# A change to a kernel

A Trainium2 kernel in raw Bass. Each change is traced through the code before it is run; then its result is given, and at the end why.

## The inputs

From the reference program:

~~~python
kernel_name = 'mk_metaformer_d1_conv_nhwc256_08bf8b'
~~~

The reference program's inputs, by name, type and shape:

~~~text
x: float32 [8, 64, 64, 256]
L0_conv_mask_h: float32 [8, 64, 64]
L0_conv_mask_w: float32 [8, 64, 64]
L0_conv_Wq: float32 [256, 256]
L0_conv_bq: float32 [256]
L0_conv_Wk: float32 [256, 256]
L0_conv_bk: float32 [256]
L0_conv_Wv: float32 [256, 256]
L0_conv_bv: float32 [256]
L0_conv_Wlepe: float32 [5, 5, 1, 256]
L0_conv_blepe: float32 [256]
L0_conv_Wo: float32 [256, 256]
L0_conv_bo: float32 [256]
L0_ffn_gate_w: float32 [256, 8]
L0_ffn_gate_b: float32 [8]
L0_ffn_w1: float32 [8, 256, 1024]
L0_ffn_b1: float32 [8, 1024]
L0_ffn_w2: float32 [8, 1024, 256]
L0_ffn_b2: float32 [8, 256]
~~~

## The kernel

This version passes the check below. Parts that the changes do not touch are left out, as marked.

~~~python
import math
from contextlib import ExitStack
import numpy as np
import concourse.bass as bass
from concourse import mybir
from concourse.alu_op_type import AluOpType as ALU
F32 = mybir.dt.float32
I32 = mybir.dt.int32
U32 = mybir.dt.uint32
ACT = mybir.ActivationFunctionType
AX_X = mybir.AxisListType.X
P = 128
HEADS = 8
KEY_DIM = 32
VCOLS = KEY_DIM + 1
LINES = 4
PAD = 2
TAPS = 25
CREDIT = 2
CHUNK = 512
FLT_MAX = 3.4028234663852886e38
NO_TOKEN = 1 << 20
class Step:
    def __init__(self, half, par, inside):
        self.half, self.par, self.inside = half, par, inside
    def plus(self, off):
        total = self.par + off
        return Step(self.half + total // 2, total % 2, self.inside)
    @property
    def index(self):
        return self.half * 2 + self.par
    def valid(self, count):
        return self.inside or 0 <= self.index < count
def run_steps(eng, first, last, lo, hi, emit, before_loop):
    for s in range(first, lo):
        emit(Step(s // 2, s % 2, False))
    before_loop(eng)
    with eng.Fori(lo // 2, hi // 2) as half:
        for par in range(2):
            emit(Step(half, par, True))
    for s in range(hi, last + 1):
        emit(Step(s // 2, s % 2, False))
def done(n):
    return n + (1 + CREDIT)
def freed(n, buffers):
    return n + (1 + CREDIT - buffers)
def metaformer_kernel(nc, x, mask_h, mask_w, wqT, bq, wkT, bk, wvT, bv, wlepe, blepe, woT, bo,
                      gate_w, gate_b, w1, b1, w2, b2, out):
    IMGS, H, W, C = x.shape
# ... lines 50 to 52 left out
    KC = C // P
    DC = P // HEADS
    STEPS = H // LINES
    ST = LINES * W
    TT = ST // P
    CAP = math.ceil(1.25 * TOK / E)
    CHUNKS = CAP // CHUNK
    SLOTS = E * CAP
    FB = F // P
    CT = CHUNK // P
    PW = W + 2 * PAD
    VROW = HEADS * VCOLS
    RT = IMG_TOK // P
    SCALING = float(KEY_DIM) ** -0.5
    assert H == W == 64 and C == 256 and CAP % (2 * CHUNK) == 0 and E % 2 == 0
    LO, HI = 2, 12
# ... lines 69 to 74 left out
    with ExitStack() as ctx:
        def sb(name, shape, dt=F32):
            return ctx.enter_context(nc.sbuf_tensor(name, shape, dt))
        def sem(name):
            return ctx.enter_context(nc.semaphore(name))
        q_img = sb("q_img", [P, KC, IMG_TOK])
        k_img = sb("k_img", [P, KC, IMG_TOK])
        v_pad = sb("v_pad", [P, KC, H + 2 * PAD, PW])
        lepe = sb("lepe", [P, KC, H, W])
        q_st = sb("q_st", [P, 2, KC, ST])
        k_st = sb("k_st", [P, 2, KC, ST])
        v_st = sb("v_st", [P, 2, TT, VCOLS, HEADS])
        sc_sb = sb("sc_sb", [P, 4 * LINES, 64])
        ex_sb = sb("ex_sb", [P, 4 * LINES, 64])
        exT_sb = sb("exT_sb", [P, 8, P])
        mx_sb = sb("mx_sb", [P, 16])
        rec_sb = sb("rec_sb", [P, 16])
        v1_st = sb("v1_st", [P, 2, TT, VCOLS, HEADS])
        x_in = sb("x_in", [P, 2, TT, C])
# ... lines 94 to 96 left out
        o2 = sb("o2", [P, 2, TT, C])
        x_r, hn = x_in, xn
        x2_st = sb("x2_st", [P, 2, TT, C])
        hT_sb = sb("hT_sb", [P, KC, ST])
        lg_st = sb("lg_st", [P, 2, TT, E])
        masks = sb("masks", [P, 2, 4, 64])
# ... lines 103 to 106 left out
        bk_sb = sb("bk_sb", [P, KC])
        bv_sb = sb("bv_sb", [P, C])
        bo_sb = sb("bo_sb", [P, C])
        wl_sb = sb("wl_sb", [P, KC, TAPS])
        bl_sb = sb("bl_sb", [P, KC])
# ... lines 112 to 114 left out
        stat = sb("stat", [P, 2, 4, 6])
        mv = sb("mv", [P, 2, 4, 2])
        veps = sb("veps", [P, 2, 4])
        rstd = sb("rstd", [P, 2, 4])
        half = sb("half", [P, 4])
# ... lines 120 to 130 left out
        CN = CT * C
        xg = [v_flat[:, n * CN:(n + 1) * CN].rearrange("p (i c) -> p i c", i=CT) for n in range(2)]
# ... lines 133 to 155 left out
        r_tot = sb("r_tot", [P, E])
        r_base = sb("r_base", [P, E])
        r_first = sb("r_first", [P, E])
        ps_s = ctx.enter_context(nc.psum_tensor("ps_s", [P, 2, 512], F32))
        ps_t = ctx.enter_context(nc.psum_tensor("ps_t", [P, 1024], F32))
        ps_p = [ctx.enter_context(nc.psum_tensor(f"ps_p{n}", [P, 512], F32)) for n in range(4)]
        ps_o = ps_t[:, :].rearrange("p (t n) -> p t n", t=TT)[:, :, 0:VROW].rearrange(
# ... lines 163 to 168 stand in the diff
        v_load = [sem(f"v_load{n}") for n in range(2)]
        xr_load = [sem(f"xr_load{n}") for n in range(2)]
# ... lines 171 to 189 stand in the diff
        r_free = sem("r_free")
        rl_load, r_chain, r_exp, r_pe, r_ready, r_scattered = (
            sem(n) for n in ("rl_load", "r_chain", "r_exp", "r_pe", "r_ready", "r_scattered"))
        w_load = [sem(f"w_load{n}") for n in range(2)]
# ... lines 194 to 203 stand in the diff
        CLEAR_DMAS = math.ceil((SLOTS + 2 * CHUNK) / P / RT)
        block = ctx.enter_context(nc.Block())
        def settle(eng):
            eng.sem_inc(passed, 1)
        def st_of(b, s):
            return b * STEPS + s.index
        def half_of(b, s):
            return b * (STEPS // 2) + s.half
        def tokens_rows(dram, b, s):
            return dram[bass.ds(b * IMG_TOK + s.index * ST, ST), :].rearrange("(t p) c -> p t c", p=P)
        def tokens_cols(dram, b, s, s2):
            img = dram[bass.ds(b * IMG_TOK, IMG_TOK), :].rearrange("(h w) c -> h w c", w=W)
            cols = img[:, bass.ds(s.index * LINES, LINES), :].rearrange("h (t s2) c -> h t s2 c", s2=2)
            return cols[:, :, s2, :]
        @block.sync
        def _(sp):
            for dst, src in ((wq_sb, wqT), (wk_sb, wkT), (wv_sb, wvT), (wo_sb, woT), (gw_sb, gate_w)):
                sp.dma_start(dst[:, :, :], src.rearrange("(c p) n -> p c n", p=P)).then_inc(consts, 16)
# ... lines 222 to 224 left out
            for dst, src in ((bv_sb, bv), (bo_sb, bo), (gb_sb, gate_b)):
                sp.dma_start(dst[:, :], src.partition_broadcast(P)).then_inc(consts, 16)
            sp.dma_start(wl_sb[:, :, :], wlepe.rearrange("(c p) k -> p c k", p=P)).then_inc(consts, 16)
# ... lines 228 to 233 left out
            for n in range(2):
                sp.sem_inc(v1_stored[n], 16)
                sp.sem_inc(qk_stored[n], 32)
                sp.sem_inc(x2_stored[n], 64)
                sp.sem_inc(lg_stored[n], 32)
            with sp.Fori(0, IMGS) as b:
                def phase1(s):
                    q = s.plus(3)
                    if q.valid(STEPS):
                        sp.wait_ge(xn_ready, freed(st_of(b, q), 2))
                        sp.dma_start(x_in[:, q.par], tokens_rows(x_t, b, q)).then_inc(x_load[q.par], 16)
                    q = s.plus(1)
                    if q.valid(STEPS):
                        if not q.inside and q.index == 0:
                            sp.wait_ge(staged, b * (2 * STEPS) + CREDIT)
                        cols = bass.ds(q.index * ST, ST)
                        sp.wait_ge(q_sb, done(st_of(b, q)))
                        sp.dma_start(q_img[:, :, cols], q_st[:, q.par]).then_inc(qk_stored[q.par], 16)
                        sp.wait_ge(k_sb, done(st_of(b, q)))
                        settle(sp)
                        sp.dma_start(k_img[:, :, cols], k_st[:, q.par]).then_inc(qk_stored[q.par], 16)
                    if s.valid(STEPS):
                        sp.wait_ge(o_sb, done(b * (2 * STEPS) + s.index))
                        sp.dma_start(tokens_rows(v1_t, b, s),
                                     v1_st[:, s.par].rearrange("p t d n -> p t (d n)")).then_inc(v1_stored[s.par], 16)
# ... lines 259 to 262 left out
                def phase2(s):
                    q = s.plus(1)
                    if q.valid(STEPS):
                        sp.wait_ge(o_ready, freed(b * (2 * STEPS) + (q.index + STEPS), 2))
                        for s2 in range(2):
                            sp.dma_start(v_st[64 * s2:64 * s2 + 64, q.par].rearrange("p t d n -> p t (d n)"),
                                         tokens_cols(v1_t, b, q, s2)).then_inc(v_load[q.par], 16)
                    if s.valid(STEPS):
                        sp.wait_ge(x2_ready, freed(st_of(b, s), 2))
                        for s2 in range(2):
                            sp.dma_start(x_r[64 * s2:64 * s2 + 64, s.par], tokens_cols(x_t, b, s, s2)
                                         ).then_inc(xr_load[s.par], 16)
                    q = s.plus(-1)
                    if q.valid(STEPS):
                        sp.wait_ge(x2_ready, done(st_of(b, q)))
                        for s2 in range(2):
                            for dram in (x2_t, out_t):
                                sp.dma_start(tokens_cols(dram, b, q, s2), x2_st[64 * s2:64 * s2 + 64, q.par]
                                             ).then_inc(x2_stored[q.par], 16)
                    q = s.plus(-2)
                    if q.valid(STEPS):
                        sp.wait_ge(lg_ready, done(st_of(b, q)))
                        for s2 in range(2):
                            sp.dma_start(tokens_cols(lg_t, b, q, s2), lg_st[64 * s2:64 * s2 + 64, q.par]
                                         ).then_inc(lg_stored[q.par], 16)
# ... lines 288 to 295 left out
            def weights(e, par):
                for dst, src in ((w1_sb[par], w1_rows[bass.ds(e * C, C), :]),
                                 (w2_sb[par], w2_rows[bass.ds(e * F, F), :])):
                    sp.dma_start(dst, src.rearrange("(c p) n -> p c n", p=P)).then_inc(w_load[par], 16)
                sp.dma_start(b1_sb[par], b1[:, bass.ds(e * FB, FB)]).then_inc(w_load[par], 16)
# ... lines 301 to 320 left out
            with sp.Fori(0, E // 2 - 1) as pair:
                for epar in range(2):
                    tokens_of_expert(pair, epar)
                    sp.wait_ge(y_taken, pair * (2 * CHUNKS) + ((epar + 1) * CHUNKS + CREDIT))
                    settle(sp)
# ... lines 326 to 330 left out
            for n in range(2):
                sp.wait_ge(x2_stored[n], 32 * IMGS * STEPS + 64)
                sp.wait_ge(scattered[n], 16 * CT * (E * CHUNKS // 2))
        @block.tensor
        def _(pe):
            for s_ in (xT_ready, q_ready, k_ready, v_ready, vT_ready, s_ready, eT_ready, o_ready,
                       oT_ready, y_ready, hT_ready, g_ready, fT_ready, f_ready):
                pe.sem_inc(s_, CREDIT)
            pe.sem_inc(h_ready, CREDIT)
# ... lines 340 to 346 stand in the diff
                            i, e = a // 2, a % 2
                            rows = slice(32 * a, 32 * a + 32)
                            line = slice(64 * r, 64 * r + 64)
                            col = 256 * c + 64 * r
                            last = nc.tensor.matmul(ps_s[64 * e:64 * e + 64, i, col:col + 64],
                                                    q_st[rows, par, c, line], k_st[rows, par, c, line],
                                                    start=True, stop=True)
                last.then_inc(s_ready, 1)
            def weights_T(g):
                pe.wait_ge(e_ready, done(g))
                pe.wait_ge(o_sb, freed(g, 1))
                for k in range(8):
                    ic, rp_ = k // 2, k % 2
                    src = ex_sb[:, LINES * ic + 2 * rp_:LINES * ic + 2 * rp_ + 2, :].rearrange("p r k -> p (r k)")
                    last = nc.tensor.transpose(ps_t[:, P * k:P * k + P], src, ident[:, :])
                last.then_inc(eT_ready, 1)
            def values(g, par):
                pe.wait_ge(eT_sb, done(g))
                settle(pe)
                for t in range(TT):
                    for c in range(KC):
                        for i in range(2):
                            for e in range(2):
                                for r in range(2):
                                    n = 4 * c + 2 * i + e
                                    rows = slice(64 * r, 64 * r + 64)
# ... lines 373 to 375 left out
                last.then_inc(o_ready, 1)
            with pe.Fori(0, IMGS) as b:
                def phase1(s):
# ... lines 379 to 381 left out
                    if s.valid(STEPS):
                        pe.wait_ge(q_sb, done(st_of(b, s)))
                        pe.wait_ge(k_sb, done(st_of(b, s)))
                        scores(g, s.par)
                    if q.valid(STEPS):
                        pe.wait_ge(xn_ready, done(n))
                        pe.wait_ge(vT_sb, freed(n, 1))
# ... lines 389 to 392 left out
                        last.then_inc(xT_ready, 1)
                        pe.wait_ge(xnT_sb_ready, done(n))
# ... lines 395 to 422 left out
                def phase2(s):
# ... lines 424 to 447 left out
                    if q.valid(STEPS):
# ... lines 449 to 454 left out
                        last.then_inc(hT_ready, 1)
                    if s.valid(STEPS):
                        pe.wait_ge(v_load[s.par], half_of(b, s) * 32 + 32)
                        values(g, s.par)
                    if q.valid(STEPS):
                        pe.wait_ge(hT_done, done(st_of(b, q)))
                        pe.wait_ge(lg_ready, freed(st_of(b, q), 1))
# ... lines 462 to 470 left out
                nc.tensor.matmul(ps_p[1][:, 0:E], ones[:, :], r_tot[:, :], start=True, stop=True).then_inc(r_pe, 1)
                pe.wait_ge(r_chain, (b + 1) * R_CHAIN)
            def transposes(n):
                pe.wait_ge(fn_ready, done(n))
                pe.wait_ge(fT_done, freed(n, 1))
# ... lines 476 to 479 left out
                last.then_inc(fT_ready, 1)
            transposes(0)
            with pe.Fori(0, E // 2) as pair:
                for par in range(2):
                    pe.wait_ge(w_load[par], pair * 64 + 64)
                    settle(pe)
                    with pe.Fori(0, CHUNKS) as j:
                        n = pair * (2 * CHUNKS) + (j + par * CHUNKS)
                        pe.wait_ge(fT_done, done(n))
                        for f in range(FB):
                            pe.wait_ge(relu_done, n * FB + (f + 1))
# ... lines 491 to 493 left out
                            last.then_inc(h_ready, 1)
                        pe.wait_ge(y_taken, freed(n, 1))
                        for i in range(CT):
                            if i == 2:
                                transposes(n + 1)
                            for f in range(FB):
                                if i == 0:
                                    pe.wait_ge(relu_done, n * FB + (f + 1 + CREDIT))
                                last = nc.tensor.matmul(ps_t[:, C * i:C * i + C], hm_sb[:, f, P * i:P * i + P],
                                                        w2_sb[par][:, f, :], start=(f == 0), stop=(f == FB - 1))
# ... lines 504 to 513 stand in the diff
                nc.scalar.activation(ex_sb[:, :, :], sc_sb[:, :, :], ACT.Exp).then_inc(e_ready, 1)
            def take_weights_T(g):
                act.wait_ge(eT_ready, done(g))
                act.wait_ge(o_ready, freed(g, 1))
# ... lines 518 to 524 stand in the diff
                    n = st_of(b, q)
                    if q.valid(STEPS):
                        act.wait_ge(xT_ready, done(n))
                        act.wait_ge(v_ready, freed(n, 1))
                        nc.scalar.activation(xnT[:, :, :].rearrange("p c t -> p (c t)"), ps_p[0][:, :], ACT.Copy
                                             ).then_inc(xnT_sb_ready, 1)
                    if s.valid(STEPS):
                        exps(g)
                    if q.valid(STEPS):
                        act.wait_ge(q_ready, done(n))
                        act.wait_ge(qk_stored[q.par], half_of(b, q) * 32 + 32)
                        act.wait_ge(s_ready, freed(b * (2 * STEPS) + q.index, 2))
                        for c in range(KC):
# ... lines 538 to 543 stand in the diff
                        act.wait_ge(vT_ready, done(n))
                        rows = bass.ds(q.index * LINES + PAD, LINES)
                        nc.scalar.activation(v_pad[:, :, rows, PAD:PAD + W],
                                             ps_p[0][:, :].rearrange("p (c r w) -> p c r w", c=KC, w=W),
                                             ACT.Copy).then_inc(vT_sb, 1)
                run_steps(act, -1, STEPS - 1, LO, HI, phase1, settle)
                def phase2(s):
                    g = b * (2 * STEPS) + (s.index + STEPS)
                    if s.valid(STEPS):
                        exps(g)
                        take_weights_T(g)
                    q = s.plus(-2)
                    if q.valid(STEPS):
                        act.wait_ge(hT_ready, done(st_of(b, q)))
                        act.wait_ge(g_ready, freed(st_of(b, q), 1))
                        nc.scalar.activation(hT_sb[:, :, :].rearrange("p c t -> p (c t)"), ps_p[2][:, :], ACT.Copy
                                             ).then_inc(hT_done, 1)
# ... lines 561 to 563 left out
            def take_fT(n):
                act.wait_ge(fT_ready, done(n))
                for c in range(KC):
                    last = nc.scalar.activation(fT_sb[:, c, :], ps_p[c][:, :], ACT.Copy)
                last.then_inc(fT_done, 1)
            take_fT(0)
            with act.Fori(0, E // 2) as pair:
                for par in range(2):
                    act.wait_ge(w_load[par], pair * 64 + 64)
                    settle(act)
                    with act.Fori(0, CHUNKS) as j:
                        n = pair * (2 * CHUNKS) + (j + par * CHUNKS)
                        act.wait_ge(f_ready, freed(n, 1))
                        for f in range(FB):
                            act.wait_ge(h_ready, n * FB + (f + 1 + CREDIT))
                            nc.scalar.activation(hm_sb[:, f, :], ps_s[:, f % 2, :], ACT.Relu,
                                                 bias=b1_sb[par][:, f:f + 1]).then_inc(relu_done, 1)
                        take_fT(n + 1)
# ... lines 582 to 591 stand in the diff
            nc.vector.memset(r_reset[:, :, 1:RT], 1.0)
            nc.vector.memset(r_reset[:, :, 0], 0.0)
            nc.vector.memset(r_cum[:, :, 0], 0.0)
            nc.vector.memset(v_st[:, :, :, :, :], 1.0)
# ... lines 596 to 642 stand in the diff
            def centred(dst, src, sp_, tiles, ready):
                for t in range(tiles):
                    last = nc.vector.tensor_scalar(dst[:, t, :], src[:, t, :], mv[:, sp_, t, 0:1],
                                                   rstd[:, sp_, t:t + 1], ALU.subtract, ALU.mult)
                last.then_inc(ready, 1)
            def route(b):
                count = [0]
                def link(ins):
                    count[0] += 1
                    ins.then_inc(r_chain, 1)
                    dve.wait_ge(r_chain, b * R_CHAIN + count[0])
# ... lines 654 to 679 left out
                link(v.tensor_tensor(r_run[:, :], ps_p[1][:, 0:E], r_run[:, :], ALU.add))
                link(v.tensor_tensor(r_pos[:, :, :], r_pos[:, :, :],
                                     r_base[:, :].unsqueeze(2).broadcast_to([P, E, RT]), ALU.add))
                link(v.tensor_scalar(r_big[:, :, :], r_pos[:, :, :], float(CAP), float(NO_TOKEN),
                                     ALU.is_gt, ALU.mult))
                link(v.tensor_tensor(r_pos[:, :, :], r_pos[:, :, :],
                                     r_first[:, :].unsqueeze(2).broadcast_to([P, E, RT]), ALU.add))
                link(v.tensor_tensor(r_pos[:, :, :], r_pos[:, :, :], r_big[:, :, :], ALU.add))
                link(v.tensor_tensor(r_pos[:, :, :], r_pos[:, :, :], r_oh[:, :, :], ALU.mult))
                link(v.tensor_reduce(r_slot[:, :], r_pos[:, :, :].rearrange("p e t -> p t e"), AX_X, ALU.add))
                dve.wait_ge(r_free, b + 1)
                link(v.tensor_scalar(r_slot_i[:, :], r_slot[:, :], -1.0, None, ALU.add))
                link(v.tensor_copy(r_pair[:, :, 0], r_tok[:, :]))
# ... lines 693 to 727 stand in the diff
                            bv_sb[:, :].unsqueeze(1).broadcast_to([P, TT, C]), ALU.add).then_inc(v_sb, 1)
                    taps(1)
                    q = s.plus(2)
# ... lines 731 to 816 stand in the diff
                    settle(dve)
                    with dve.Fori(0, CHUNKS // 2) as jj:
                        for par in range(2):
                            h = pair * CHUNKS + (jj + epar * (CHUNKS // 2))
                            n = h * 2 + par
                            prepare((n + 1, h + par), 1 - par)
                            dve.wait_ge(yo_free, freed(n, 2))
                            nc.vector.tensor_copy(tok_s[:, par], tok_g[:, par, :, 0])
                            nc.vector.tensor_copy(prob_s[:, par].unsqueeze(2), tok_g[:, par, :, 1:2].bitcast(F32)
                                                  ).then_inc(tok_taken, 1)
                            dve.wait_ge(f_ready, done(n))
                            nc.vector.tensor_tensor(
                                y_sb, ps_t[:, :].rearrange("p (i c) -> p i c", i=CT),
                                b2_sb[epar].unsqueeze(1).broadcast_to([P, CT, C]), ALU.add).then_inc(y_taken, 1)
# ... lines 831 to 841 stand in the diff
                            link(nc.vector.tensor_tensor(r_sb, r_sb, m_sb, ALU.mult))
                            link(nc.vector.tensor_scalar(m_sb, y_sb, 0.0, 0.0, ALU.mult, ALU.is_equal))
# ... lines 844 to 849 stand in the diff
            pool.sem_inc(yo_free, CREDIT)
            pool.sem_inc(r_free, 1)
            nc.gpsimd.memset(ident[:, :], 0.0).then_inc(made, 1)
            nc.gpsimd.iota(r_pair[:, :, :], pattern=[[0, 2 * RT]], base=NO_TOKEN, channel_multiplier=0
                           ).then_inc(r_ready, 1)
            pool.wait_ge(made, 3)
            nc.gpsimd.affine_select(out=ident[:, :], in_=ident[:, :], compare_op=ALU.not_equal, fill=1.0,
                                    base=0, pattern=[[-1, P]], channel_multiplier=1).then_inc(made, 1)
            nc.gpsimd.affine_select(out=upper[:, :], in_=ones[:, :], compare_op=ALU.is_gt, fill=0.0,
                                    base=0, pattern=[[1, P]], channel_multiplier=-1).then_inc(made, 1)
            nc.gpsimd.iota(r_slot_i[:, :], pattern=[[1, RT]], base=0, channel_multiplier=RT).then_inc(r_ready, 1)
            nc.gpsimd.iota(tok_g[:, 0, 0:CT, 0:2], pattern=[[CAP, E]], base=0, channel_multiplier=0
# ... lines 862 to 866 left out
            rows = (SLOTS + 2 * CHUNK) // P
# ... lines 868 to 873 left out
            def inverse_deviation(k, tiles, seen, n, eps, eps_sem, out_sem):
# ... lines 875 to 879 left out
                nc.gpsimd.tensor_tensor(rstd[:, k, 0:tiles], veps[:, k, 0:tiles], half[:, 0:tiles], ALU.pow
                                        ).then_inc(out_sem, 1)
            with pool.Fori(0, IMGS) as b:
                def phase1(s):
                    q = s.plus(2)
                    if q.valid(STEPS):
                        inverse_deviation(0, TT, stat1, st_of(b, q), 1e-6, eps1, rstd1)
                run_steps(pool, -2, STEPS - 3, LO, HI, phase1, settle)
                for n in range(2):
                    pool.wait_ge(qk_stored[n], b * (16 * STEPS) + (16 * STEPS + 32))
                    settle(pool)
                def phase2(s):
                    q = s.plus(1)
                    if q.valid(STEPS):
                        pool.wait_ge(s_ready, freed(b * (2 * STEPS) + (q.index + STEPS), 2))
                        settle(pool)
                        cols = bass.ds(q.index * LINES, LINES)
                        for dst, src in ((q_st, q_img), (k_st, k_img)):
                            nc.gpsimd.tensor_copy(
                                dst[:, q.par].rearrange("p c (w h) -> p c w h", h=H),
                                src[:, :, :].rearrange("p c (h w) -> p c w h", w=W)[:, :, cols, :]
                            ).then_inc(staged, 1)
                    if s.valid(STEPS):
                        pool.wait_ge(xr_load[s.par], half_of(b, s) * 32 + 32)
                        nc.gpsimd.tensor_tensor(x_r[:, s.par], x_r[:, s.par],
                                                bo_sb[:, :].unsqueeze(1).broadcast_to([P, TT, C]), ALU.add
                                                ).then_inc(xb_ready, 1)
                    q = s.plus(-1)
                    if q.valid(STEPS):
                        inverse_deviation(1, TT, stat2, st_of(b, q), 1e-5, eps2, rstd2)
# ... lines 910 to 968 left out
def kernel(x, L0_conv_mask_h, L0_conv_mask_w, L0_conv_Wq, L0_conv_bq, L0_conv_Wk, L0_conv_bk, L0_conv_Wv,
# ... lines 970 to 973 left out
    def rows(a):
        return np.ascontiguousarray(a)
# ... lines 976 to 1003 left out
~~~

## The check

Each version is built for the chip and then run in the instruction-level simulator with its race detector on. The run must end, and the outputs must be finite and agree with the reference within bounds. A version can fail by a data race, a semaphore race, a deadlock, NaN or inf, wrong values, a read of memory that it has not written, or a refusal by the build. The simulator fills memory that was never written with NaN and refuses most reads of bytes that still belong to an earlier tile.

## Change 1, to the kernel above

~~~diff
--- before.py
+++ after.py
@@ -163,6 +163,7 @@
             "p t (n d) -> p t n d", n=HEADS)
         consts = sem("consts_loaded")
         made = sem("constants_made")
+        bk_scaled = sem("bk_scaled")
         x_load = [sem(f"x_load{n}") for n in range(2)]
         qk_stored = [sem(f"qk_stored{n}") for n in range(2)]
         v1_stored = [sem(f"v1_stored{n}") for n in range(2)]
@@ -171,19 +172,18 @@
         x2_stored = [sem(f"x2_stored{n}") for n in range(2)]
         lg_stored = [sem(f"lg_stored{n}") for n in range(2)]
         stat1, eps1, rstd1, xn_ready = sem("stat1"), sem("eps1"), sem("rstd1"), sem("xn_ready")
-        st_c = sem("stats_chain")
         xT_ready, xnT_sb_ready = sem("xT_ready"), sem("xnT_sb_ready")
         q_ready, k_ready, v_ready = sem("q_ready"), sem("k_ready"), sem("v_ready")
         q_sb, k_sb, v_sb = sem("q_sb"), sem("k_sb"), sem("v_sb")
         vT_ready, vT_sb = sem("vT_ready"), sem("vT_sb")
-        tap0, tap1 = sem("taps_chunk0"), sem("taps_chunk1")
-        s_ready, sm_done, mx_done, sub_done = sem("s_ready"), sem("sm_done"), sem("mx_done"), sem("sub_done")
+        conv_done = sem("conv_done")
+        chain = sem("vector_chain")
+        s_ready, sub_done = sem("s_ready"), sem("sub_done")
         e_ready, eT_ready, eT_sb = sem("e_ready"), sem("eT_ready"), sem("eT_sb")
-        o_ready, rec_done, o_sb = sem("o_ready"), sem("rec_done"), sem("o_sb")
+        o_ready, o_sb = sem("o_ready"), sem("o_sb")
         staged, xb_ready = sem("staged"), sem("xb_ready")
         oT_ready, oT_done, y_ready, x2_ready = sem("oT_ready"), sem("oT_done"), sem("y_ready"), sem("x2_ready")
         stat2, eps2, rstd2, hn_ready = sem("stat2"), sem("eps2"), sem("rstd2"), sem("hn_ready")
-        st_c2 = sem("stats_chain2")
         hT_ready, hT_done, g_ready, lg_ready = sem("hT_ready"), sem("hT_done"), sem("g_ready"), sem("lg_ready")
         passed = sem("passed")
         table_cleared = sem("table_cleared")
@@ -194,10 +194,10 @@
         tok_load = [sem(f"tok_load{n}") for n in range(2)]
         gathered = [sem(f"gathered{n}") for n in range(2)]
         scattered = [sem(f"scattered{n}") for n in range(2)]
-        f_stat, f_aggr, f_eps, f_rstd, fn_ready = (sem(n) for n in ("f_stat", "f_aggr", "f_eps", "f_rstd", "fn_ready"))
+        f_aggr, f_eps, f_rstd, fn_ready = (sem(n) for n in ("f_aggr", "f_eps", "f_rstd", "fn_ready"))
         tok_taken, yo_free = sem("tok_taken"), sem("yo_free")
-        fT_ready, fT_done, h_ready, relu_done, f_ready, y_taken, y_chain, yo_ready = (
-            sem(n) for n in ("fT_ready", "fT_done", "h_ready", "relu_done", "f_ready", "y_taken", "y_chain", "yo_ready"))
+        fT_ready, fT_done, h_ready, relu_done, f_ready, y_taken, yo_ready = (
+            sem(n) for n in ("fT_ready", "fT_done", "h_ready", "relu_done", "f_ready", "y_taken", "yo_ready"))
         CONST_DMAS = 5 + 3 + 3 + 1 + 8
         R_TOTALS = 7 + (E - 1) + 3
         R_CHAIN = R_TOTALS + 12
@@ -340,7 +340,7 @@
             pe.wait_ge(consts, 16 * CONST_DMAS)
             pe.wait_ge(made, 5)
             def scores(g, par):
-                pe.wait_ge(sm_done, freed(g, 1))
+                pe.wait_ge(sub_done, freed(g, 1))
                 for c in range(KC):
                     for r in range(LINES):
                         for a in range(4):
@@ -504,10 +504,11 @@
                         last.then_inc(f_ready, 1)
         @block.scalar
         def _(act):
-            for s_ in (xnT_sb_ready, q_sb, vT_sb, e_ready, eT_sb, hT_done, fT_done, relu_done):
+            for s_ in (xnT_sb_ready, q_sb, k_sb, vT_sb, e_ready, eT_sb, hT_done, fT_done, relu_done):
                 act.sem_inc(s_, CREDIT)
             act.wait_ge(consts, 16 * CONST_DMAS)
             act.wait_ge(made, 5)
+            act.wait_ge(bk_scaled, 1)
             def exps(g):
                 act.wait_ge(sub_done, done(g))
                 act.wait_ge(eT_ready, freed(g, 1))
@@ -518,7 +519,7 @@
                 nc.scalar.activation(exT_sb[:, :, :].rearrange("p k q -> p (k q)"), ps_t[:, :], ACT.Copy
                                      ).then_inc(eT_sb, 1)
             with act.Fori(0, IMGS) as b:
-                act.wait_ge(tap1, b * (TAPS * STEPS // 2) + 1)
+                act.wait_ge(conv_done, b + 1)
                 def phase1(s):
                     g = b * (2 * STEPS) + s.index
                     q = s.plus(1)
@@ -538,6 +539,11 @@
                             last = nc.scalar.activation(q_st[:, q.par, c, :], ps_p[1][:, ST * c:ST * c + ST],
                                                         ACT.Identity, bias=bq_sb[:, c:c + 1])
                         last.then_inc(q_sb, 1)
+                        act.wait_ge(k_ready, done(n))
+                        for c in range(KC):
+                            last = nc.scalar.activation(k_st[:, q.par, c, :], ps_p[2][:, ST * c:ST * c + ST],
+                                                        ACT.Identity, bias=bk_sb[:, c:c + 1], scale=SCALING)
+                        last.then_inc(k_sb, 1)
                     if s.valid(STEPS):
                         take_weights_T(g)
                     if q.valid(STEPS):
@@ -582,10 +588,10 @@
         @block.vector
         def _(dve):
             nc.disable_value_cache = True
-            for s_ in (stat1, xn_ready, k_sb, v_sb, sm_done, mx_done, sub_done, rec_done, o_sb,
+            for s_ in (stat1, xn_ready, v_sb, sub_done, o_sb,
                        oT_done, x2_ready, stat2, hn_ready, lg_ready, fn_ready, y_taken, yo_ready, tok_taken):
                 dve.sem_inc(s_, CREDIT)
-            dve.sem_inc(tap1, 1)
+            dve.sem_inc(conv_done, 1)
             nc.vector.memset(ones[:, :], 1.0).then_inc(made, 1)
             nc.vector.memset(r_run[:, :], 0.0)
             nc.vector.memset(half[:, :], -0.5)
@@ -596,47 +602,70 @@
             nc.vector.memset(v1_st[:, :, :, :, :], 1.0)
             nc.vector.memset(v_pad[:, :, :, :], 0.0).then_inc(made, 1)
             dve.wait_ge(consts, 16 * CONST_DMAS)
+            nc.vector.tensor_scalar(bk_sb[:, :], bk_sb[:, :], SCALING, None, ALU.mult).then_inc(bk_scaled, 1)
             dve.wait_ge(made, 5)
             dve.wait_ge(r_ready, 5)
             dve.wait_ge(table_cleared, 16 * CLEAR_DMAS)
-            def soft1(g, m):
+            links = [0]
+            def linked():
+                links[0] += 1
+                return links[0]
+            def chain_restarts():
+                if links[0]:
+                    dve.wait_ge(chain, links[0])
+                    dve.sem_clear(chain)
+                links[0] = 0
+            def soft1(g, m, taps):
                 dve.wait_ge(s_ready, done(g))
-                dve.wait_ge(e_ready, freed(g, 1))
                 nc.vector.tensor_tensor(
                     sc_sb[:, :, :].rearrange("p (a r) k -> p a r k", r=LINES),
                     ps_s[:, :, :].rearrange("p i (c r k) -> p (i c) r k", c=KC, k=64),
-                    masks[:, m, :, :].unsqueeze(2).broadcast_to([P, 4, LINES, 64]), ALU.add).then_inc(sm_done, 1)
-                dve.wait_ge(sm_done, done(g))
-                nc.vector.tensor_reduce(mx_sb[:, :], sc_sb[:, :, :], AX_X, ALU.max).then_inc(mx_done, 1)
-                dve.wait_ge(mx_done, done(g))
+                    masks[:, m, :, :].unsqueeze(2).broadcast_to([P, 4, LINES, 64]), ALU.add).then_inc(chain, 1)
+                masked = linked()
+                taps(1)
+                dve.wait_ge(chain, masked)
+                nc.vector.tensor_reduce(mx_sb[:, :], sc_sb[:, :, :], AX_X, ALU.max).then_inc(chain, 1)
+                greatest = linked()
+                taps(1)
+                dve.wait_ge(chain, greatest)
                 nc.vector.tensor_tensor(sc_sb[:, :, :], sc_sb[:, :, :],
                                         mx_sb[:, :].unsqueeze(2).broadcast_to([P, 16, 64]), ALU.subtract
                                         ).then_inc(sub_done, 1)
-            def normalised(g, dst):
+            def normalised(g, dst, taps):
                 dve.wait_ge(o_ready, done(g))
                 nc.vector.reciprocal(rec_sb[:, :].rearrange("p (t n) -> p t n", t=TT), ps_o[:, :, :, KEY_DIM]
-                                     ).then_inc(rec_done, 1)
-                dve.wait_ge(rec_done, done(g))
+                                     ).then_inc(chain, 1)
+                inverted = linked()
+                taps(1)
+                dve.wait_ge(chain, inverted)
                 nc.vector.tensor_tensor(
                     dst, ps_o[:, :, :, 0:KEY_DIM],
                     rec_sb[:, :].rearrange("p (t n) -> p t n", t=TT).unsqueeze(3).broadcast_to(
                         [P, TT, HEADS, KEY_DIM]), ALU.mult).then_inc(o_sb, 1)
-            def conv(cnt, c, chain, rows, cols, out_view, first, last_):
-                for k in range(first, last_):
-                    src = v_pad[:, c, rows(k // 5), cols(k % 5)]
-                    if k == 0:
-                        nc.vector.tensor_scalar(out_view, src, wl_sb[:, c, 0:1], bl_sb[:, c:c + 1],
-                                                ALU.mult, ALU.add).then_inc(chain, 1)
-                    else:
-                        dve.wait_ge(chain, cnt + k)
-                        nc.vector.scalar_tensor_tensor(out_view, src, wl_sb[:, c, k:k + 1], out_view,
-                                                       ALU.mult, ALU.add).then_inc(chain, 1)
-            def stats(src, sp_, tiles, n, st_sem, out_sem):
+            def convolution(c, window, out_view, first, count):
+                at = [first, 0]
+                def taps(k):
+                    for tap in range(at[0], min(at[0] + k, first + count)):
+                        src = v_pad[:, c, window(tap // 5, tap % 5)[0], window(tap // 5, tap % 5)[1]]
+                        if at[1]:
+                            dve.wait_ge(chain, at[1])
+                        if tap == 0:
+                            nc.vector.tensor_scalar(out_view, src, wl_sb[:, c, 0:1], bl_sb[:, c:c + 1],
+                                                    ALU.mult, ALU.add).then_inc(chain, 1)
+                        else:
+                            nc.vector.scalar_tensor_tensor(out_view, src, wl_sb[:, c, tap:tap + 1], out_view,
+                                                           ALU.mult, ALU.add).then_inc(chain, 1)
+                        at[:] = tap + 1, linked()
+                return taps
+            def no_taps(k):
+                pass
+            def stats(src, sp_, tiles, out_sem, taps):
                 for t in range(tiles):
                     last = nc.vector.bn_stats(stat[:, sp_, t, :], src[:, t, :])
-                last.then_inc(st_sem, 1)
-                dve.wait_ge(st_sem, n + 1)
-                settle(dve)
+                last.then_inc(chain, 1)
+                counted = linked()
+                taps(1)
+                dve.wait_ge(chain, counted)
                 for t in range(tiles):
                     last = nc.vector.bn_aggr(mv[:, sp_, t, :], stat[:, sp_, t, :])
                 last.then_inc(out_sem, 1)
@@ -693,35 +722,25 @@
                 link(v.tensor_copy(r_pair[:, :, 1:2].bitcast(F32), r_mx[:, :].unsqueeze(2)))
                 link(v.tensor_scalar(r_tok[:, :], r_tok[:, :], float(IMG_TOK), None, ALU.add))
                 assert count[0] == R_CHAIN
-            SPLIT = (0, 4, 8, 13), (13, 17, 21, 25)
+            PAIRS = STEPS // 2
             with dve.Fori(0, IMGS) as b:
                 def phase1(s):
                     g = b * (2 * STEPS) + s.index
-                    def taps(k):
-                        j = s.half - 1
-                        if not (s.inside or 0 <= j < STEPS // 2):
-                            return
-                        if k == 0 and s.par == 0:
-                            top = s.half * 2 if (s.inside or s.half < STEPS // 2) else STEPS - 1
-                            dve.wait_ge(vT_sb, done(b * STEPS + top))
-                        conv(b * (TAPS * STEPS // 2) + j * TAPS, 0, tap0,
-                             lambda kh: bass.ds(j * (2 * LINES) + kh, 2 * LINES), lambda kw: slice(kw, kw + W),
-                             lepe[:, 0, bass.ds(j * (2 * LINES), 2 * LINES), :], SPLIT[s.par][k], SPLIT[s.par][k + 1])
-                    if s.valid(STEPS):
-                        soft1(g, 0)
-                    taps(0)
+                    taps = no_taps
+                    j = s.half - 1
+                    if 0 <= j < PAIRS:
+                        if s.par == 0:
+                            dve.wait_ge(vT_sb, done(b * STEPS + min(2 * s.half, STEPS - 1)))
+                        taps = convolution(
+                            0, lambda kh, kw: (slice(2 * LINES * j + kh, 2 * LINES * (j + 1) + kh), slice(kw, kw + W)),
+                            lepe[:, 0, 2 * LINES * j:2 * LINES * (j + 1), :], (0, 13)[s.par], (13, 12)[s.par])
+                    if s.valid(STEPS):
+                        soft1(g, 0, taps)
+                    taps(1)
                     q = s.plus(1)
                     n = st_of(b, q)
                     if q.valid(STEPS):
-                        dve.wait_ge(k_ready, done(n))
-                        dve.wait_ge(qk_stored[q.par], half_of(b, q) * 32 + 32)
-                        dve.wait_ge(s_ready, freed(b * (2 * STEPS) + q.index, 2))
-                        for c in range(KC):
-                            last = nc.vector.tensor_scalar(k_st[:, q.par, c, :], ps_p[2][:, ST * c:ST * c + ST],
-                                                           bk_sb[:, c:c + 1], SCALING, ALU.add, ALU.mult)
-                        last.then_inc(k_sb, 1)
                         dve.wait_ge(v_ready, done(n))
-                        dve.wait_ge(o_ready, freed(b * (2 * STEPS) + q.index, 2))
                         nc.vector.tensor_tensor(
                             v_st[:, q.par, :, 0:KEY_DIM, :].rearrange("p t d n -> p t (d n)"),
                             ps_p[3][:, :].rearrange("p (t c) -> p t c", t=TT),
@@ -731,86 +750,80 @@
                     n = st_of(b, q)
                     if q.valid(STEPS):
                         dve.wait_ge(x_load[q.par], half_of(b, q) * 16 + 16)
-                        stats(x_in[:, q.par], 0, TT, n, st_c, stat1)
+                        stats(x_in[:, q.par], 0, TT, stat1, taps)
+                        taps(3)
                         dve.wait_ge(rstd1, n + 1)
-                        dve.wait_ge(xT_ready, freed(n, 2))
                         centred(xn[:, q.par], x_in[:, q.par], 0, TT, xn_ready)
-                    taps(2)
-                    if s.valid(STEPS):
+                    if s.valid(STEPS):
+                        taps(4)
                         dve.wait_ge(v1_stored[s.par], half_of(b, s) * 16 + 16)
-                        normalised(g, v1_st[:, s.par, :, 0:KEY_DIM, :].rearrange("p t d n -> p t n d"))
-                run_steps(dve, -2, STEPS + 1, LO, HI, phase1, settle)
+                        normalised(g, v1_st[:, s.par, :, 0:KEY_DIM, :].rearrange("p t d n -> p t n d"), taps)
+                    taps(TAPS)
+                    chain_restarts()
+                for s in range(-2, STEPS + 2):
+                    phase1(Step(s // 2, s % 2, False))
                 def phase2(s):
                     g = b * (2 * STEPS) + (s.index + STEPS)
-                    def taps(k):
-                        j = s.half + s.par
-                        if not (s.inside or 0 <= j < STEPS // 2):
-                            return
-                        cols = j * (2 * LINES)
-                        sp_ = SPLIT[1 - s.par]
-                        conv(b * (TAPS * STEPS // 2) + (j * TAPS + 1), 1, tap1,
-                             lambda kh: slice(kh, kh + H), lambda kw: bass.ds(cols + kw, 2 * LINES),
-                             lepe[:, 1, :, bass.ds(cols, 2 * LINES)], sp_[k], sp_[k + 1])
-                    if s.valid(STEPS):
-                        soft1(g, 1)
+                    taps = no_taps
+                    j = s.half + s.par
+                    if 0 <= j < PAIRS:
+                        taps = convolution(
+                            1, lambda kh, kw: (slice(kh, kh + H), slice(2 * LINES * j + kw, 2 * LINES * (j + 1) + kw)),
+                            lepe[:, 1, :, 2 * LINES * j:2 * LINES * (j + 1)], (13, 0)[s.par], (12, 13)[s.par])
+                    if s.valid(STEPS):
+                        soft1(g, 1, taps)
+                    taps(1)
                     q = s.plus(-1)
                     n = st_of(b, q)
                     if q.valid(STEPS):
                         dve.wait_ge(oT_ready, done(n))
-                        dve.wait_ge(y_ready, freed(n, 1))
-                        dve.wait_ge(tap0, (b + 1) * (TAPS * STEPS // 2))
-                        dve.wait_ge(tap1, b * (TAPS * STEPS // 2) + (q.half * TAPS + (TAPS + 1)))
-                        cols = bass.ds(q.index * LINES, LINES)
+                        cols = slice(q.index * LINES, q.index * LINES + LINES)
                         for c in range(KC):
                             last = nc.vector.tensor_tensor(
                                 oT_sb[:, c, :].rearrange("p (w h) -> p w h", h=H),
                                 ps_p[0][:, ST * c:ST * c + ST].rearrange("p (w h) -> p w h", h=H),
                                 lepe[:, c, :, cols].rearrange("p h w -> p w h"), ALU.add)
                         last.then_inc(oT_done, 1)
-                    taps(0)
-                    if q.valid(STEPS):
-                        dve.wait_ge(y_ready, done(n))
+                        taps(3)
                         dve.wait_ge(xb_ready, n + 1)
                         dve.wait_ge(x2_stored[q.par], half_of(b, q) * 64 + 64)
+                        dve.wait_ge(y_ready, done(n))
                         nc.vector.tensor_tensor(x2_st[:, q.par].rearrange("p t c -> p (t c)"), ps_p[1][:, :],
                                                 x_r[:, q.par].rearrange("p t c -> p (t c)"), ALU.add
                                                 ).then_inc(x2_ready, 1)
+                        taps(1)
                         dve.wait_ge(x2_ready, done(n))
-                        stats(x2_st[:, q.par], 1, TT, n, st_c2, stat2)
+                        stats(x2_st[:, q.par], 1, TT, stat2, taps)
+                        taps(2)
+                        dve.wait_ge(rstd2, n + 1)
+                        centred(hn[:, q.par], x2_st[:, q.par], 1, TT, hn_ready)
                     taps(1)
-                    if q.valid(STEPS):
-                        dve.wait_ge(rstd2, n + 1)
-                        dve.wait_ge(hT_ready, freed(n, 2))
-                        centred(hn[:, q.par], x2_st[:, q.par], 1, TT, hn_ready)
-                    taps(2)
+                    if s.valid(STEPS):
+                        normalised(g, o2[:, s.par].rearrange("p t (d n) -> p t n d", n=HEADS), taps)
                     q = s.plus(-2)
                     n = st_of(b, q)
-                    if s.valid(STEPS):
-                        dve.wait_ge(oT_ready, freed(st_of(b, s), 2))
-                        normalised(g, o2[:, s.par].rearrange("p t (d n) -> p t n d", n=HEADS))
                     if q.valid(STEPS):
                         dve.wait_ge(g_ready, done(n))
                         dve.wait_ge(lg_stored[q.par], half_of(b, q) * 32 + 32)
                         nc.vector.tensor_tensor(
                             lg_st[:, q.par], ps_p[3][:, 0:TT * E].rearrange("p (t e) -> p t e", t=TT),
                             gb_sb[:, :].unsqueeze(1).broadcast_to([P, TT, E]), ALU.add).then_inc(lg_ready, 1)
-                run_steps(dve, -1, STEPS + 1, LO, HI, phase2, settle)
+                    taps(TAPS)
+                    chain_restarts()
+                    if s.index == 2 * PAIRS - 2:
+                        dve.sem_inc(conv_done, 1)
+                for s in range(-1, STEPS + 2):
+                    phase2(Step(s // 2, s % 2, False))
                 route(b)
             def prepare(n, par):
                 dve.wait_ge(gathered[par], n[1] * (16 * CT) + 16 * CT)
                 n = n[0]
-                for i in range(CT):
-                    last = nc.vector.bn_stats(stat[:, 0, i, :], xg[par][:, i, :])
-                last.then_inc(f_stat, 1)
-                dve.wait_ge(f_stat, n + 1)
-                settle(dve)
-                for i in range(CT):
-                    last = nc.vector.bn_aggr(mv[:, 0, i, :], stat[:, 0, i, :])
-                last.then_inc(f_aggr, 1)
+                stats(xg[par], 0, CT, f_aggr, no_taps)
                 dve.wait_ge(f_rstd, n + 1)
                 dve.wait_ge(fT_ready, freed(n, 1))
                 centred(fn, xg[par], 0, CT, fn_ready)
             prepare((0, 0), 0)
+            chain_restarts()
             with dve.Fori(0, E // 2) as pair:
                 for epar in range(2):
                     dve.wait_ge(w_load[epar], pair * 64 + 64)
@@ -831,11 +844,9 @@
                             dve.wait_ge(y_taken, done(n))
                             dve.wait_ge(tok_taken, done(n))
                             prob = prob_s[:, par].unsqueeze(2).broadcast_to([P, CT, C])
-                            links = [0]
-                            def link(ins, n=n, links=links):
-                                links[0] += 1
-                                ins.then_inc(y_chain, 1)
-                                dve.wait_ge(y_chain, n * 6 + links[0])
+                            def link(ins):
+                                ins.then_inc(chain, 1)
+                                dve.wait_ge(chain, linked())
                             link(nc.vector.tensor_tensor(y_sb, y_sb, prob, ALU.mult))
                             link(nc.vector.tensor_scalar(r_sb, y_sb, -1e4, 1e4, ALU.max, ALU.min))
                             link(nc.vector.tensor_tensor(m_sb, y_sb, y_sb, ALU.is_equal))
@@ -844,6 +855,7 @@
                             settle(dve)
                             link(nc.vector.copy_predicated(r_sb, m_sb.bitcast(U32), y_sb))
                             nc.vector.tensor_tensor(yo[par], r_sb, xg[par], ALU.add).then_inc(yo_ready, 1)
+                            chain_restarts()
         @block.gpsimd
         def _(pool):
             pool.sem_inc(staged, CREDIT)
~~~

### Trace

1. The hunks, in order.
- Semaphores: `bk_scaled`, `conv_done` and `chain` appear. `st_c`, `st_c2`, `tap0`, `tap1`, `sm_done`, `mx_done`, `rec_done`, `f_stat` and `y_chain` go.
- Tensor: `scores` waits on `sub_done` in place of `sm_done` (`ps_s`).
- Scalar: credit for `k_sb`; waits on `bk_scaled` and `conv_done`; computes `k_st` from `ps_p[2]`.
- Vector start: credits; `bk_sb` scaled in place.
- Vector helpers: `linked`, `chain_restarts`, `soft1`, `normalised`, `convolution`, `stats` (its `settle` goes).
- Vector phase 1: unrolled; k removed; waits on `o_ready` and `xT_ready` removed; taps spread; `vT_sb` wait earlier.
- Vector phase 2: unrolled; waits on `y_ready` freed, `tap0`, `tap1`, `hT_ready` and `oT_ready` freed removed; `conv_done` incremented.
- Experts: `prepare` uses `stats`; `link` uses `chain`.

2. k on ScalarE. Old value: `(x + bk) * SCALING`. New: `scale=SCALING` with bias `bk_sb` holding bk·SCALING. The Trainium skill's ScalarE page gives func(scale·in + bias), so the values agree. VectorE waits `consts` before scaling, and ScalarE waits `bk_scaled >= 1` before any k. PSUM input, SBUF output and a [P,1] bias are legal, as in the q lines above it.

3. Is `k_st[q.par]` free when ScalarE writes it? The q lines just before wait `qk_stored[q.par]` at half·32+32 and `s_ready` freed by 2. Each slot use adds 32 (both DMAs), so q=2 needs 64: the primed 32 plus both stores of step 0. Image 1, q=0 waits for scores of g=30, which read the staged slot. The removed VectorE waits were these same ones, now carried by ScalarE. `scores` and sync still wait on `k_sb`; its credit of 2 moved with it.

4. Can the new k wait deadlock? ScalarE step s does xnT(s+1), exps(s), q, k, weights_T(s), vT. k(s+1) on TensorE must not stand behind `values(s)`, which needs `eT_sb(s)`. TensorE's lines 395 to 422 are left out, so its order there is not shown; nor is the line that frees `ps_p[2]`, which should be a `k_sb` wait. The printed lines show no cycle: q precedes weights_T on ScalarE already, and exps(s) still precedes k.

5. `scores(g)` waiting `sub_done` of g-1: the subtract follows the mask add that reads `ps_s`, through `masked` and `greatest`, so the wait is stronger. Between the two VectorE waits only on its own `chain`, so no cycle arises.

6. Does `soft1(g)` overwrite `sc_sb` while exps(g-1) reads it, with `e_ready` gone? `normalised(g-1)` earlier on VectorE waits `o_ready` done(g-1); `values` waits `eT_sb`, which follows `eT_ready`, which follows `e_ready(g-1)`. g=16 follows normalised(15) of phase 1. Ordered.

7. The other removed waits.
- `v_st`: step s writes slot (s+1)%2, last read by values(s-1); `normalised(s-1)` waited its `o_ready` one step earlier. Image 1, step -1 follows normalised of index 14.
- `xn`: step s writes n=s+2, old reader transpose s. `v_ready` done(s+1) was waited in the same step, and xT(s) precedes it on TensorE, whose matmuls complete in order.
- `hn` is `xn`: step s writes for s-1, old reader hT(s-3); `g_ready` of s-3 was waited at the end of step s-1, and TensorE waits `hT_done` before g. The next image's `xn[0]` follows `g_ready(15)` at step 17.
- `oT_sb`: `y_ready` done(n-1) was waited one step before.
- `o2`: at s the old reader is oT(s-2); step s has waited `oT_ready` of s-1.
All close.

8. Does `chain` admit a semaphore race? In `soft1`: mask add is 1, a tap is 2, then `wait_ge(chain, 1)`. Two increments may be outstanding, but both are VectorE completions, and the Trainium skill describes that queue as strict FIFO, so the first to arrive is the mask add. Reduce is 3; the next tap waits 2 and counts 4; subtract waits 3. Emission order equals count order, because `linked()` directly follows each emission.

9. The clear: `dve.wait_ge(chain, links[0])` demands every increment issued since the last clear, then `sem_clear`, and later instructions on the same stream issue afterwards. No other engine touches `chain`. Is the count right inside dynamic loops? Every step of the image body ends in `chain_restarts`, `route` uses `r_chain`, the call after `prepare((0, 0), 0)` zeroes it, and each `par` body ends with it. Every trip therefore enters at 0. In the expert body `stats` is 1 and the links are 2 onward. Closed.

10. Convolution, chunk 0: s=2 has j=0, taps 0 to 12; s=3 taps 13 to 24; s=16 and 17 have j=7. s=2 waits vT of step 2; padded rows 0 to 11 need image rows up to 9, which steps 0 to 2 provide. s=16 waits step 15 by `min`. The wait now precedes soft1(s); vT(s) is made in ScalarE's step s-1, which needs nothing of VectorE's step s.

11. Chunk 1: s=-1 has half -1, par 1, j=0, first 13 taps; s=0 the other 12. s=13 and 14 give j=7, and s=15 gives j=8, none. Reading columns of q=0 happens at s=1, of q=2 at s=3, of q=14 at s=15, each after the end-of-step wait that completes the group. Chunk 0 ended in phase 1. Taps within a step wait the previous tap's number, and `at[1]` of 0 at tap 13 is safe after that same wait. `taps(TAPS)` drains each step. Largest window: 56+4 to 68, equal to `H + 2 * PAD`.

12. `conv_done`: primed to 1, plus 1 after step 14 once `chain` has been waited. ScalarE waits 1 for b=0 and 2 for b=1, so `v_pad` is rewritten only after all taps.

13. `stats` without `settle`: `wait_ge(chain, counted)` still precedes the first `bn_aggr`, and later ones follow in FIFO. No printed wait uses `passed`. `mv` reuse follows the kept `rstd1`, `rstd2` and `f_rstd` waits. `x2_ready` done(n) still guards `bn_stats`, and the x2 add keeps `xb_ready`, `x2_stored` and `y_ready`. `CT`=4 fits `stat`'s third dimension.

14. Weighing: no failure follows from the printed lines. The riskiest new access is the reset of `chain` under several outstanding increments, closed by `dve.wait_ge(chain, links[0])`. The remaining doubt is TensorE's unseen order around k in step 4. The forecast is a pass.

Verdict before the run: it passes the check (chance of passing: 82 in 100).

### Result

The version passed the check.

## Why change 1 passed

A near version failed with a semaphore race:

~~~text
SemaphoreRace: Pool (I-7442) waits for semaphore $101 constants_made >= 3, which can be met by Pool (I-7437) (incremented it to 1), DVE (I-3795) (incremented it to 2), DVE (I-3803) (incremented it to 3) and also by DVE (I-3795) (incremented it to 2), DVE (I-3803) (incremented it to 3), DVE (I-3805) (incremented it to 4): on hardware the wait may pass after either.
~~~

From that version to this one:

~~~diff
--- before.py
+++ after.py
@@ -164,4 +164,5 @@
         consts = sem("consts_loaded")
         made = sem("constants_made")
+        bk_scaled = sem("bk_scaled")
         x_load = [sem(f"x_load{n}") for n in range(2)]
         qk_stored = [sem(f"qk_stored{n}") for n in range(2)]
@@ -338,5 +339,5 @@
             pe.sem_inc(h_ready, CREDIT)
             pe.wait_ge(consts, 16 * CONST_DMAS)
-            pe.wait_ge(made, 6)
+            pe.wait_ge(made, 5)
             def scores(g, par):
                 pe.wait_ge(sub_done, freed(g, 1))
@@ -507,5 +508,6 @@
                 act.sem_inc(s_, CREDIT)
             act.wait_ge(consts, 16 * CONST_DMAS)
-            act.wait_ge(made, 6)
+            act.wait_ge(made, 5)
+            act.wait_ge(bk_scaled, 1)
             def exps(g):
                 act.wait_ge(sub_done, done(g))
@@ -601,6 +603,6 @@
             nc.vector.memset(v_pad[:, :, :, :], 0.0).then_inc(made, 1)
             dve.wait_ge(consts, 16 * CONST_DMAS)
-            nc.vector.tensor_scalar(bk_sb[:, :], bk_sb[:, :], SCALING, None, ALU.mult).then_inc(made, 1)
-            dve.wait_ge(made, 6)
+            nc.vector.tensor_scalar(bk_sb[:, :], bk_sb[:, :], SCALING, None, ALU.mult).then_inc(bk_scaled, 1)
+            dve.wait_ge(made, 5)
             dve.wait_ge(r_ready, 5)
             dve.wait_ge(table_cleared, 16 * CLEAR_DMAS)
~~~

Scaling `bk_sb` needs a completion signal to ScalarE, and the easiest place to break was the shared startup semaphore `made`. Before Pool's `pool.wait_ge(made, 3)`, exactly three increments exist: Pool's memset of `ident`, and VectorE's memsets of `ones` and `v_pad`. The remaining two of the five come from the `affine_select`s behind that wait. So 3 can be reached in only one way, and 5 means all done.

The near version put the scaling on `made` and raised the other waits to 6. VectorE issues that instruction after waiting only for `consts`, not for Pool, so VectorE alone could supply three. The message lists this: I-7437, I-3795 and I-3803, or I-3795, I-3803 and I-3805. By the differing lines, I-3805 is likely the scaling, I-7437 is likely the `ident` memset, and I-7442 carries the wait `pool.wait_ge(made, 3)`.

With `.then_inc(bk_scaled, 1)` and `act.wait_ge(bk_scaled, 1)`, the fourth early producer is gone from `made` and ScalarE still waits for the scaled bias. The rule, from the message: a threshold must not be reachable by different sets of increments. `chain` keeps it too: one engine increments it, and it is waited to its full count before `sem_clear`.

On a chip. No chip run of this version is shown, and a pass in the simulator leaves that open.

The trace in hindsight. The forecast was right. Steps 8 and 9 close the largest new risk, `chain`, by recounted order and by the full wait before the clear. Step 2 closes the value and order of `bk_sb`, but never counts `made`: three increments for `pool.wait_ge(made, 3)`, then two more for 5. That is the point the near version broke, and the trace left it untested. Step 4 rested on left-out TensorE lines; the pass settles, in the simulator, its doubts about a cycle and about freeing `ps_p[2]`.

To carry over. When a change adds a producer at startup, recount every wait on the semaphore it might share: a partial threshold such as 3 must not become reachable without one of its intended producers. A semaphore of its own avoids this.
